# A change to a kernel

A Trainium2 kernel in raw Bass. Each change is traced through the code before it is run; then its result is given, and at the end why.

## The reference

~~~python
import numpy as np
import jax
import jax.numpy as jnp
def _softmax(x, axis=-1):
    return jax.nn.softmax(x, axis=axis)
def _gelu(x):
    return jax.nn.gelu(x, approximate=True)
def _silu(x):
    return jax.nn.silu(x)
def _sigmoid(x):
    return jax.nn.sigmoid(x)
def _layernorm(x, axis=-1, eps=1e-05):
    m = jnp.mean(x, axis=axis, keepdims=True)
    v = jnp.var(x, axis=axis, keepdims=True)
    return (x - m) / jnp.sqrt(v + eps)
def _scatter_add(tgt, idx, src, axis=0):
    return tgt.at[idx].add(src)
def _segment_sum(src, seg, n):
    return jax.ops.segment_sum(src, seg, n)
kernel_name = 'mk_hybrid_d1_jaxref_r4_621779'
def setup_inputs(seed: int=0):
    np.random.seed(seed)
    _w = jnp.asarray
    def _L0_attn_a_setup():
        import jax, jax.numpy as jnp
        import numpy as np
        NUM_HEADS = 16
        HIDDEN = 256
        HEAD_DIM = HIDDEN // NUM_HEADS
        GROUP_SIZE = 64
        def _attention(q, k, v, head_dim):
            scores = jnp.einsum('bghqd,bghkd->bghqk', q, k) / head_dim ** 0.5
            w = jax.nn.softmax(scores, axis=-1)
            return jnp.einsum('bghqk,bghkd->bghqd', w, v)
        key = jax.random.key(seed)
        k1, k2, k3 = jax.random.split(key, 3)
        hidden_states = jax.random.normal(k1, (2, 2048, HIDDEN), dtype=jnp.float32)
        w_qkv = jax.random.normal(k2, (3 * HIDDEN, HIDDEN), dtype=jnp.float32) * 0.02
        b_qkv = jax.random.normal(k3, (3 * HIDDEN,), dtype=jnp.float32) * 0.02
        return {'hidden_states': hidden_states, 'w_qkv': w_qkv, 'b_qkv': b_qkv}
    _L0_attn_a_in = _L0_attn_a_setup()
    def _L0_attn_b_setup():
        import jax, jax.numpy as jnp
        import numpy as np
        HIDDEN = 256
        HEADS = 16
        BATCH = 2
        SEQ = 512
        key = jax.random.key(seed)
        k1, k2, k3 = jax.random.split(key, 3)
        x = jax.random.normal(k1, (BATCH, SEQ, HIDDEN), dtype=jnp.float32)
        w_qkv = jax.random.normal(k2, (3 * HIDDEN, HIDDEN), dtype=jnp.float32)
        w_o = jax.random.normal(k3, (HIDDEN, HIDDEN), dtype=jnp.float32)
        return {'x': x, 'w_qkv': w_qkv, 'w_o': w_o}
    _L0_attn_b_in = _L0_attn_b_setup()
    def _L0_ffn_setup():
        import jax, jax.numpy as jnp
        import numpy as np
        key = jax.random.key(seed)
        k1, k2, k3, k4 = jax.random.split(key, 4)
        B, T, M = (4, 512, 256)
        E, F = (16, 1024)
        x = jax.random.normal(k1, (B, T, M), dtype=jnp.float32) * 0.02
        Wg = jax.random.normal(k2, (M, E), dtype=jnp.float32) * 0.02
        w1 = jax.random.normal(k3, (E, M, F), dtype=jnp.float32) * 0.02
        w2 = jax.random.normal(k4, (E, F, M), dtype=jnp.float32) * 0.02
        return {'x': x, 'Wg': Wg, 'w1': w1, 'w2': w2}
    _L0_ffn_in = _L0_ffn_setup()
    _d = {'L0_attn_a_hidden_states': _L0_attn_a_in['hidden_states'], 'L0_attn_a_w_qkv': _L0_attn_a_in['w_qkv'], 'L0_attn_a_b_qkv': _L0_attn_a_in['b_qkv'], 'L0_attn_b_w_qkv': _L0_attn_b_in['w_qkv'], 'L0_attn_b_w_o': _L0_attn_b_in['w_o'], 'L0_ffn_Wg': _L0_ffn_in['Wg'], 'L0_ffn_w1': _L0_ffn_in['w1'], 'L0_ffn_w2': _L0_ffn_in['w2']}
    _x0 = _d['L0_attn_a_hidden_states']
    _d['L0_attn_a_hidden_states'] = jax.random.normal(jax.random.fold_in(jax.random.key(seed), 1), (16, 1024, 256), dtype=_x0.dtype)
    del _x0
    return _d
def reference(L0_attn_a_hidden_states, L0_attn_a_w_qkv, L0_attn_a_b_qkv, L0_attn_b_w_qkv, L0_attn_b_w_o, L0_ffn_Wg, L0_ffn_w1, L0_ffn_w2):
    def _L0_attn_a_ref(hidden_states, w_qkv, b_qkv):
        import jax, jax.numpy as jnp
        import numpy as np
        NUM_HEADS = 16
        HIDDEN = 256
        HEAD_DIM = HIDDEN // NUM_HEADS
        GROUP_SIZE = 64
        def _attention(q, k, v, head_dim):
            scores = jnp.einsum('bghqd,bghkd->bghqk', q, k) / head_dim ** 0.5
            w = jax.nn.softmax(scores, axis=-1)
            return jnp.einsum('bghqk,bghkd->bghqd', w, v)
        b, n, _ = hidden_states.shape
        h, d, G = (NUM_HEADS, HEAD_DIM, GROUP_SIZE)
        ng = n // G
        half = G // 2
        qkv = hidden_states @ w_qkv.T + b_qkv
        qkv = qkv.reshape(b, n, 3, h, d).transpose(2, 0, 3, 1, 4)
        q, k, v = (qkv[0], qkv[1], qkv[2])
        def grp(x):
            return x.reshape(b, h, ng, G, d).transpose(0, 2, 1, 3, 4)
        q, k, v = (grp(q), grp(k), grp(v))
        q1, q2 = (q[:, :, :, :half], q[:, :, :, half:])
        k1, k2 = (k[:, :, :, :half], k[:, :, :, half:])
        v1, v2 = (v[:, :, :, :half], v[:, :, :, half:])
        q2 = jnp.roll(q2, -half, axis=2)
        k2 = jnp.roll(k2, -half, axis=2)
        v2 = jnp.roll(v2, -half, axis=2)
        out1 = _attention(q1, k1, v1, d)
        out2 = _attention(q2, k2, v2, d)
        out = jnp.concatenate([out1, out2], axis=3)
        out = jnp.concatenate([out[:, :, :, :half], jnp.roll(out[:, :, :, half:], half, axis=2)], axis=3)
        out = out.transpose(0, 2, 1, 3, 4).reshape(b, n, h * d)
        return out
    def _L0_attn_b_ref(x, w_qkv, w_o):
        import jax, jax.numpy as jnp
        import numpy as np
        HIDDEN = 256
        HEADS = 16
        BATCH = 2
        SEQ = 512
        b, s, hid = x.shape
        heads = HEADS
        d = hid // heads
        qkv = x @ w_qkv.T * hid ** (-0.5)
        qkv = qkv.reshape(b, s, 3, heads, d)
        q = jnp.transpose(qkv[:, :, 0], (0, 2, 1, 3))
        k = jnp.transpose(qkv[:, :, 1], (0, 2, 1, 3))
        v = jnp.transpose(qkv[:, :, 2], (0, 2, 1, 3))
        scores = jnp.einsum('bhqd,bhkd->bhqk', q, k) * d ** (-0.5)
        attn = jax.nn.softmax(scores, axis=-1) * (s / np.sqrt(s - 1.0))
        out = jnp.einsum('bhqk,bhkd->bhqd', attn, v) * s ** (-0.5)
        out = jnp.transpose(out, (0, 2, 1, 3)).reshape(b, s, hid)
        return out @ w_o.T * hid ** (-0.5)
    def _L0_ffn_ref(x, Wg, w1, w2):
        import jax, jax.numpy as jnp
        import numpy as np
        d = x.shape[-1]
        xr = x.reshape(-1, d)
        S = xr.shape[0]
        E = Wg.shape[1]
        C = (S + E - 1) // E
        gate = jax.nn.softmax(xr @ Wg, axis=-1)
        idx = jnp.argmax(gate, axis=1)
        gates_s = jnp.take_along_axis(gate, idx[:, None], axis=1)[:, 0]
        onehot = jax.nn.one_hot(idx, E, dtype=jnp.int32)
        loc = jnp.sum((jnp.cumsum(onehot, axis=0) - 1) * onehot, axis=1)
        valid = loc < C
        loc_pad = jnp.minimum(loc, C)
        dispatched = jnp.zeros((E, C + 1, d), dtype=x.dtype).at[idx, loc_pad].set(xr)
        dispatched = dispatched[:, :C]
        h = jax.nn.relu(jnp.einsum('ecm,emf->ecf', dispatched, w1))
        expert_out = jnp.einsum('ecf,efm->ecm', h, w2)
        gathered = expert_out[idx, jnp.minimum(loc, C - 1)]
        combined = gathered * (gates_s * valid.astype(x.dtype))[:, None]
        return combined.reshape(x.shape)
    x = L0_attn_a_hidden_states
    x = x + _L0_attn_a_ref(_layernorm(x, axis=-1), L0_attn_a_w_qkv, L0_attn_a_b_qkv)
    x = x + _L0_ffn_ref(_layernorm(x, axis=-1), L0_ffn_Wg, L0_ffn_w1, L0_ffn_w2)
    x = x + _L0_attn_b_ref(_layernorm(x, axis=-1), L0_attn_b_w_qkv, L0_attn_b_w_o)
    x = x + _L0_ffn_ref(_layernorm(x, axis=-1), L0_ffn_Wg, L0_ffn_w1, L0_ffn_w2)
    return x
_drawn_inputs = setup_inputs
def setup_inputs(seed=0):
    import zlib
    import numpy as np
    out = dict(_drawn_inputs(seed))
    spreads = {}
    factors = {}
    for name, (base, spread) in spreads.items():
        noise = np.random.default_rng([zlib.crc32(name.encode()), seed]).standard_normal(out[name].shape)
        drawn = base * np.exp(spread * noise) if base else spread * noise
        out[name] = jnp.asarray(drawn.astype(out[name].dtype))
    for name, factor in factors.items():
        out[name] = (out[name] * factor).astype(out[name].dtype)
    return out
~~~

## The kernel

This version passes the check below. Parts that the changes do not touch are left out, as marked.

~~~python
from contextlib import ExitStack
import concourse.bass as bass
from concourse import mybir
ALU = mybir.AluOpType
ACT = mybir.ActivationFunctionType
AX_X = mybir.AxisListType.X
F32 = mybir.dt.float32
F32R = mybir.dt.float32r
BF16 = mybir.dt.bfloat16
U32 = mybir.dt.uint32
EPS = 1e-5
def tools(nc, ctx, stage):
    own = []
    def sb(name, shape, dt):
        return ctx.enter_context(nc.sbuf_tensor(f"{stage}_{name}", shape, dt))
    def ps(name, shape):
        return ctx.enter_context(nc.psum_tensor(f"{stage}_{name}", shape, F32))
    def sem(name):
        own.append(nc.alloc_semaphore(f"{stage}_{name}"))
        return own[-1]
# ... lines 21 to 25 left out
def row(view, g):
    if isinstance(g, int):
        return view[g]
    letters = "a b c d e"[:2 * (len(view.shape) - 1) - 1]
    return view[bass.ds(g, 1)].rearrange(f"o {letters} -> (o {letters[0]}){letters[1:]}")
def after(eng, sem, value):
    if isinstance(value, int) and value <= 0:
        return
    eng.wait_ge(sem, value)
# ... lines 35 to 45 left out
    def __init__(self, eng, sem, per, before=0):
        self.eng, self.sem, self.per, self.before, self.n = eng, sem, per, before, 0
# ... lines 48 to 57 left out
    last = None
    products = [p for a_hi, a_lo, b_hi, b_lo in operands for p in ((a_hi, b_hi), (a_hi, b_lo), (a_lo, b_hi))]
    for n, (a, b) in enumerate(products):
        last = nc.tensor.matmul(out, a, b, start=start and n == 0, stop=stop and n == len(products) - 1, **kw)
    return last
class Shared:
    def __init__(self, nc, ctx):
        self.ident = ctx.enter_context(nc.sbuf_tensor("ident", [128, 128], F32))
# ... lines 66 to 77 left out
    def settle(self, eng):
        eng.sem_inc(self.settled, 1)
def window_attention_stage(nc, T, x, wT, bias, att):
    N, D = x.shape
    G = 512
    NG = N // G
    H, HD, W = 16, 16, 32
# ... lines 85 to 87 left out
    with ExitStack() as ctx:
        sb, ps, sem = tools(nc, ctx, "a")
        X = [sb(f"x{s}", [128, 4, D], F32) for s in range(2)]
# ... lines 91 to 101 left out
        OT = [sb(f"oT{s}", [128, 4, 128], F32) for s in range(2)]
        O = [sb(f"o{s}", [128, H, HD], F32) for s in range(2)]
# ... lines 104 to 109 left out
        rden = sb("rden", [128, H], F32)
# ... lines 111 to 119 left out
        psO = ps("psO", [128, 4, 128])
        psX = ps("psX", [128, 4, 4, 32])
        w_loaded, w_hi_ready, w_split, set_up = sem("w_loaded"), sem("w_hi_ready"), sem("w_split"), sem("set_up")
        x_loaded, att_stored = [sem("x_loaded0"), sem("x_loaded1")], [sem("att_stored0"), sem("att_stored1")]
# ... lines 124 to 128 left out
        pv_done, oT_ready, turned = sem("pv_done"), sem("oT_ready"), sem("turned")
        o_ready, o_used, dve_seq, pool_seq = sem("o_ready"), sem("o_used"), sem("dve_seq"), sem("pool_seq")
        first_keys_ready = sem("first_keys_ready")
        var_ready = sem("var_ready")
        mx_ready, rden_ready = sem("mx_ready"), sem("rden_ready")
# ... lines 134 to 394 left out
        def _(pe):
# ... lines 396 to 416 left out
            def scores(g, s, t):
# ... lines 418 to 423 left out
                for c in range(2):
                    for w in range(4):
                        tok = slice(128 * t + 32 * w, 128 * t + 32 * w + 32)
                        for r in range(2):
                            rows = slice(64 * r, 64 * r + 64)
# ... lines 429 to 431 left out
            def values(g, s, t):
                n = 4 * g + t
                if t == 0:
                    pe.wait_ge(proj_taken, 8 * g + 8)
                pe.wait_ge(pt_ready, 4 * n + 4)
                after(pe, oT_ready, n)
                for c in range(4):
                    for h in range(4):
                        last = nc.tensor.matmul(psO[32 * h:32 * h + 32, c, :], VA[s][:, t, 4 * c + h, :], PT[t % 2][:, 8 * (c % 2) + 4 * (c // 2) + h, :],
                                                start=True, stop=True)
                last.then_inc(pv_done, 1)
# ... lines 443 to 484 left out
def routing_stage(nc, T, R, stage, x, Wg, att=None, x_out=None):
    N, D = x.shape
    E, C, CH = R.E, R.C, R.columns
    TI = 8
    G = 128 * TI
# ... lines 490 to 495 left out
    XB = 3 if att is None else 2
# ... lines 497 to 499 left out
    with ExitStack() as ctx:
        sb, ps, sem = tools(nc, ctx, stage)
        X = [sb(f"x{r}", [128, TI, D], F32) for r in range(XB)]
# ... lines 503 to 539 left out
        rows = sb("rows", [128, 128], F32)
# ... lines 541 to 547 left out
        psE = ps("psE", [128, G // 4])
# ... lines 549 to 555 left out
        x_loaded = [sem(f"x_loaded{r}") for r in range(XB)]
# ... lines 557 to 590 left out
        def _(pool):
# ... lines 592 to 617 left out
            def entries(g):
# ... lines 619 to 621 left out
                for v in range(2):
                    nc.gpsimd.tensor_tensor(entry[s][:, :, v], onehot[s][:].unsqueeze(3).broadcast_to([128, TI, E, CE]),
                                            what[s][:, v].unsqueeze(2).broadcast_to([128, TI, E, CE]), ALU.mult).then_inc(entry_ready, 1)
# ... lines 625 to 630 left out
        def _(act):
            def normalise(q):
                act.wait_ge(shift_ready, q + 1)
                after(act, xT_done, q - 1)
                for t in range(TI):
                    last = nc.scalar.activation(XN[q % 2][:, t, :], XO[q % 3][:, t, :], ACT.Identity,
                                                bias=shift[q % 2][:, t:t + 1], scale=rstd[q % 2][:, t:t + 1])
                last.then_inc(xn_ready, 1)
            def take_transposed(q):
                act.wait_ge(xT_done, q + 1)
                after(act, by_expert_done, q - 1)
                nc.scalar.activation(xT[q % 2][:], psT[:], ACT.Copy).then_inc(xT_ready, 1)
            def take_by_expert(q):
                act.wait_ge(by_expert_done, q + 1)
                after(act, logits_done, q)
                nc.scalar.activation(logits_by_expert[:], psE[:], ACT.Copy).then_inc(by_expert_taken, 1)
# ... lines 647 to 657 left out
        def _(dve):
# ... lines 659 to 661 left out
            def add_attention(q):
                dve.wait_ge(x_loaded[q % XB], 16 * (q // XB + 1))
# ... lines 664 to 669 left out
            def measure(q, t):
                if t == 0:
# ... lines 672 to 674 left out
                    else:
                        dve.wait_ge(x_loaded[q % XB], 16 * (q // XB + 1))
# ... lines 677 to 683 left out
            def choose(g, ahead):
# ... lines 685 to 694 left out
                nc.vector.tensor_tensor(below[:].rearrange("p (j h) e -> p j h e", h=2), by_tile,
                                        halves(mx).unsqueeze(3).broadcast_to([128, TI // 2, 2, E]), ALU.subtract).then_inc(below_ready, 1)
# ... lines 697 to 718 left out
            def encode(g):
# ... lines 720 to 724 left out
                nc.vector.reciprocal(share[:], total[:]).then_inc(share_ready, 1)
# ... lines 726 to 739 left out
                nc.vector.tensor_tensor(what[s][:, 1], in_column[:], wide(share[:]), ALU.mult).then_inc(codes_ready, 1)
                after(dve, table_done, g - 1)
                nc.vector.tensor_tensor(in_row[s][:], rows[:].unsqueeze(1).broadcast_to([128, TI, 128]),
                                        place_row[:].unsqueeze(2).broadcast_to([128, TI, 128]), ALU.is_equal).then_inc(in_row_ready, 1)
# ... lines 744 to 819 left out
def expert_stage(nc, T, R, stage, x, w1, w2):
    N = x.shape[0]
    E, D, F = w1.shape
    C = R.C
    G = 512 if C % 1024 == 0 else C // 2
# ... lines 825 to 827 left out
    with ExitStack() as ctx:
        sb, ps, sem = tools(nc, ctx, stage)
# ... lines 830 to 847 left out
        Y = [sb(f"y{s}", [128, TI, D], F32) for s in range(2)]
        psT = ps("psT", [128, 2, 512])
        psH = [ps(f"psH{s}", [128, 512]) for s in range(2)]
        psE = [ps(f"psE{s}", [128, 4, D]) for s in range(2)]
# ... lines 852 to 859 left out
        def load_weights(sp, e):
            sp.dma_start(w1_raw[:], row(w1.rearrange("e (k p) f -> e p k f", p=128), e)).then_inc(w_loaded, 16)
            sp.dma_start(w2_raw[:], row(w2.rearrange("e (f p) d -> e p f d", p=128), e)).then_inc(w_loaded, 16)
        QUARTERS = [(w1_raw, w1_hi, w1_lo, 0), (w1_raw, w1_hi, w1_lo, 1), (w2_raw, w2_hi, w2_lo, 0), (w2_raw, w2_hi, w2_lo, 1)]
# ... lines 864 to 917 left out
        def _(act):
# ... lines 919 to 921 left out
            def split_x_hi(g, s):
                act.wait_ge(xT_done, g + 1)
                after(act, h_done, NF * (g - 1))
                nc.scalar.activation(xhi[s][:], psT[:, :, 0:G], ACT.Copy).then_inc(hi_ready, 1)
            def split_w_hi(s, e, c):
# ... lines 927 to 929 left out
                raw, hi, _, part = QUARTERS[c]
                nc.scalar.activation(quarter(hi[s], part), quarter(raw, part), ACT.Copy).then_inc(hi_written, 1)
# ... lines 932 to 950 left out
        def _(dve):
# ... lines 952 to 966 left out
            def normalise(g, q):
                dve.wait_ge(std_ready, g + 1)
                nc.vector.reciprocal(rstd[:], std[:]).then_inc(rstd_ready, 1)
                dve.wait_ge(rstd_ready, g + 1)
                after(dve, xT_done, g)
                for t in range(TI):
                    last = nc.vector.tensor_scalar(XN[:, t, :], XG[q][:, t, :], mv[:, t, 0:1], rstd[:, t:t + 1], ALU.subtract, ALU.mult)
                last.then_inc(xn_ready, 1)
# ... lines 975 to 977 left out
            def split_w_lo(s, e, c):
                dve.wait_ge(hi_written, 4 * e + c + 1)
                raw, hi, lo, part = QUARTERS[c]
# ... lines 981 to 1025 left out
            for t in range(TI):
# ... lines 1027 to 1030 left out
                nc.vector.scalar_tensor_tensor(out=Y[1][:, t, :], in0=psE[1][:, t, :], scalar=gate[q][:, t:t + 1],
                                               in1=XG[q][:, t, :], op0=ALU.mult, op1=ALU.add).then_inc(last_y_ready, 1)
# ... lines 1033 to 1075 left out
def projection_stage(nc, T, stage, x, wT, qk, v):
    N, D = x.shape
    G = 512
    NG = N // G
    H, HD = 16, 16
# ... lines 1081 to 1083 left out
    with ExitStack() as ctx:
        sb, ps, sem = tools(nc, ctx, stage)
        X = [sb(f"x{s}", [128, 4, D], F32) for s in range(2)]
# ... lines 1087 to 1103 left out
        x_loaded, qkv_stored = [sem(f"x_loaded{s}") for s in range(2)], [sem(f"qkv_stored{s}") for s in range(2)]
# ... lines 1105 to 1112 left out
        def _(sp):
            sp.dma_start(X[0][:], xg_[0, 0]).then_inc(x_loaded[0], 16)
            sp.dma_start(w_raw[:], wT.rearrange("(k p) n -> p k n", p=128)).then_inc(w_loaded, 16)
            sp.dma_start(X[1][:], xg_[1, 0]).then_inc(x_loaded[1], 16)
            def store_qkv(g, s, i):
                half = slice(G * s, G * s + G)
                sp.wait_ge(qk_lo_ready, 4 * g + 4)
                for part in range(2):
                    cs = slice(2 * part, 2 * part + 2)
                    for r, buf in ((2 * part, QKH), (2 * part + 1, QKL)):
                        sp.dma_start(row(qkb, i)[r, :, half].rearrange("(c p) n -> p c n", p=128), buf[s][:, cs, :].bitcast(F32)).then_inc(qkv_stored[s], 16)
                sp.wait_ge(v_ready, 2 * g + 2)
                sp.dma_start(row(vb[s], i), VA[s][:]).then_inc(qkv_stored[s], 16)
            def group(g, s, i):
                if next_is_there(g, 2):
                    sp.wait_ge(xn_ready, g + 1)
                    sp.dma_start(X[s][:], row(xg_[s], i + 1)).then_inc(x_loaded[s], 16)
# ... lines 1130 to 1136 left out
        def _(pool):
            for s in range(2):
                nc.gpsimd.memset(VA[s][:, :, :, HD:HD + 1], 1.0).then_inc(set_up, 1)
        @block.scalar
        def _(act):
# ... lines 1142 to 1145 left out
            def split_hi(g, s):
                act.wait_ge(xT_done, g + 1)
                after(act, v_done, 2 * g - 2)
                nc.scalar.activation(xhi[s][:], psT[:], ACT.Copy).then_inc(hi_ready, 1)
            deviation(0)
            act.wait_ge(w_loaded, 16)
            nc.scalar.activation(w_hi[:], w_raw[:], ACT.Copy).then_inc(w_hi_ready, 1)
            split_hi(0, 0)
            deviation(1)
            def group(g, s, i):
                after(act, qkv_stored[s], 80 * i)
                for c in range(4):
                    act.wait_ge(qk_done, 4 * g + c + 1)
                    nc.scalar.activation(QKH[s][:, c, :], psQ[c % 2][:], ACT.Copy, scale=D ** -0.5).then_inc(qk_hi_ready, 1)
                    if c == 2 and next_is_there(g):
                        split_hi(g + 1, 1 - s)
                for c in range(2):
                    act.wait_ge(v_done, 2 * g + c + 1)
                    nc.scalar.activation(VA[s][:, :, 2 * c:2 * c + 2, 0:HD].rearrange("p h t d -> p t h d"),
                                         psV[c][:].rearrange("p t (h d) -> p t h d", h=H), ACT.Copy, scale=D ** -0.5).then_inc(v_ready, 1)
# ... lines 1166 to 1169 left out
        def _(dve):
            def measure(g, s, i):
                dve.wait_ge(x_loaded[s], 16 * (i + 1))
# ... lines 1173 to 1182 left out
            def normalise(g, s):
                dve.wait_ge(std_ready, g + 1)
                nc.vector.reciprocal(rstd[:], std[:]).then_inc(rstd_ready, 1)
                dve.wait_ge(rstd_ready, g + 1)
                after(dve, xT_done, g - 1)
                for t in range(4):
                    last = nc.vector.tensor_scalar(XN[s][:, t, :], X[s][:, t, :], mv[:, t, 0:1], rstd[:, t:t + 1],
                                                   ALU.subtract, ALU.mult)
                last.then_inc(xn_ready, 1)
# ... lines 1192 to 1203 left out
            def group(g, s, i):
                for c in range(4):
                    dve.wait_ge(qk_hi_ready, 4 * g + c + 1)
                    nc.vector.scalar_tensor_tensor(out=QKL[s][:, c, :], in0=psQ[c % 2][:], scalar=D ** -0.5,
                                                   in1=QKH[s][:, c, :].bitcast(F32), op0=ALU.mult, op1=ALU.subtract).then_inc(qk_lo_ready, 1)
# ... lines 1209 to 1219 left out
        def _(pe):
            def transposes(g, s):
                pe.wait_ge(xn_ready, g + 1)
                after(pe, lo_ready, g)
                for t in range(4):
                    for k in range(2):
                        last = nc.tensor.transpose(psT[:, k, 128 * t:128 * t + 128], XN[s][:, t, 128 * k:128 * k + 128], T.ident[:])
# ... lines 1227 to 1229 left out
            def group(g, s, i):
# ... lines 1231 to 1237 left out
                for c in range(2):
                    after(pe, v_ready, 2 * g + c - 1)
                    for t in range(2):
                        tok = slice(256 * c + 128 * t, 256 * c + 128 * t + 128)
                        last = three_pass(nc, psV[c][:, t, :], [(xhi[s][:, k, tok], xlo[s][:, k, tok], w_hi[:, k, 2 * D:], w_lo[:, k, 2 * D:])
# ... lines 1243 to 1249 stand in the diff
    H, HD = 16, 16
    PB = H // 2
    NP = B * PB
    KC = S // 128
# ... lines 1254 to 1263 stand in the diff
        K = [sb(f"k{j}", [128, S], F32R) for j in range(4)]
        V = [sb(f"v{j}", [128, 2, 2, KC // 2, HD + 1], F32) for j in range(4)]
        P = sb("p", [128, 4 * KC, 512], F32)
        best = [sb(f"best{s}", [128, 2, 2, KC], F32) for s in range(2)]
        mx = [sb(f"mx{s}", [128, 2 * KC], F32) for s in range(2)]
        nm = [sb(f"nm{s}", [2 * KC, 128], F32) for s in range(2)]
# ... lines 1270 to 1277 stand in the diff
        X = [sb(f"x{n}", [128, D], F32) for n in range(PB)]
        Y = [sb(f"y{n}", [128, D], F32) for n in range(PB)]
        w_raw = sb("w_raw", [128, 2, D], F32)
        w_hi = sb("w_hi", [128, 2, D], F32R)
        w_lo = sb("w_lo", [128, 2, D], F32R)
        psM = [ps(f"psM{s}", [128, 2, 512]) for s in range(2)]
        psE = ps("psE", [128, 3, 512])
        psO = ps("psO", [128, 512])
        w_loaded, w_hi_ready, w_ready = sem("w_loaded"), sem("w_hi_ready"), sem("w_ready")
        ones_ready = [sem(f"ones_ready{a}") for a in range(2)]
        end_hi_ready, end_lo_ready, end_y_ready = sem("end_hi_ready"), sem("end_lo_ready"), sem("end_y_ready")
        qk_loaded = [sem(f"qk_loaded{j}") for j in range(4)]
        v_loaded = [sem(f"v_loaded{j}") for j in range(4)]
        max_loaded = [sem(f"max_loaded{j}") for j in range(4)]
        x_loaded = [sem(f"x_loaded{n}") for n in range(PB)]
        y_stored = [sem(f"y_stored{n}") for n in range(PB)]
# ... lines 1294 to 1308 stand in the diff
            return isinstance(p, int) and p <= 0
        def batches(pair):
            for b in range(B):
                for pb in range(PB):
                    pair(b * PB + pb, pb, b)
        def ahead(pp, pb, i):
            return (pp + 1, (pb + 1) % 4, i + LEAD) if i < KC - LEAD else (pp + 2, (pb + 2) % 4, i + LEAD - KC)
        def turn_of(pp, pb, b, n):
            return b * 2 + (pb + n) // 4
        def turned_unit(pp, pb):
            return pp - 4, (pb + 4) % 8 // 4, pb % 4
        def out_unit(pp, pb, b):
            return pp - 9, (b - 1, pb - 1) if pb > 0 else (b - 2, PB - 1)
        def has_turned(pp):
            return not (isinstance(pp, int) and pp < 4)
        def has_out(pp):
            return not (isinstance(pp, int) and pp < 9)
        def load_queries(eng, pp, j):
            for a in range(2):
                r = 64 * a
                eng.dma_start(Q[j][r:r + 32, :].bitcast(F32), row(qkp, pp)[a, 0:2]).then_inc(qk_loaded[j], 16)
                eng.dma_start(Q[j][r + 32:r + 48, :].bitcast(F32), row(qkp, pp)[a, 0]).then_inc(qk_loaded[j], 16)
        def load_keys(eng, pp, j):
            for a in range(2):
# ... lines 1333 to 1335 left out
                eng.dma_start(K[j][r:r + 16, :].bitcast(F32), row(qkp, pp)[a, 2]).then_inc(qk_loaded[j], 16)
                eng.dma_start(K[j][r + 16:r + 48, :].bitcast(F32), row(qkp, pp)[a, 2:4]).then_inc(qk_loaded[j], 16)
        def load_values(eng, pp, j):
            eng.dma_start(V[j][:].rearrange("p s x k w -> p s (x k w)"), vp[pp % PB, pp // PB]).then_inc(v_loaded[j], 16)
        @block.sync
        def _(sp):
# ... lines 1342 to 1345 left out
            def load_max(pp, j):
                sp.wait_ge(nm_lo_ready, pp + 1)
                for a in range(2):
                    r = 64 * a + QROW
# ... lines 1350 to 1365 stand in the diff
            sp.dma_start(w_raw[:], woT.rearrange("(k p) n -> p k n", p=128)).then_inc(w_loaded, 16)
            load_max(0, 0)
            for n in range(PB):
                load_x(0, n)
            def pair(pp, pb, b):
                if there(pp + 3):
                    after(sp, e_done, pp * NG)
                    T.settle(sp)
# ... lines 1374 to 1385 stand in the diff
            for n in range(PB):
                sp.wait_ge(y_stored[n], 16 * B)
        @block.gpsimd
        def _(pool):
            for j in range(4):
                nc.gpsimd.memset(K[j][96:128, :].bitcast(F32), 1.0).then_inc(ones_ready[1], 1)
            def split_max(p, j, turn_before):
                s = j % 2
                pool.wait_ge(nm_ready, p + 1)
                after(pool, max_loaded[(j + 2) % 4], turn_before * 64)
                T.settle(pool)
                nc.gpsimd.tensor_copy(nm_hi[s][:], nm[s][:]).then_inc(nm_hi_ready, 1)
                pool.wait_ge(nm_hi_ready, p + 1)
# ... lines 1399 to 1405 stand in the diff
                nc.gpsimd.tensor_copy(oT_hi[:, k, span], oT[slot][:]).then_inc(xo_hi_ready, 1)
                pool.wait_ge(xo_hi_ready, u + 1)
                T.settle(pool)
                nc.gpsimd.tensor_tensor(oT_lo[:, k, span], oT[slot][:], oT_hi[:, k, span].bitcast(F32), ALU.subtract).then_inc(xo_lo_ready, 1)
            def add_x(u, b, n):
                pool.wait_ge(x_loaded[n], 16 * b + 16)
                T.settle(pool)
                pool.wait_ge(y_scaled, u + 1)
                T.settle(pool)
                nc.gpsimd.tensor_tensor(Y[n][:], Y[n][:], X[n][:], ALU.add).then_inc(y_ready, 1)
# ... lines 1416 to 1428 left out
        def _(act):
# ... lines 1430 to 1434 left out
            nc.scalar.activation(w_hi[:], w_raw[:], ACT.Copy).then_inc(w_hi_ready, 1)
            def take_max(p, j):
                act.wait_ge(mT_done, p + 1)
                after(act, nm_lo_ready, p - 1)
                nc.scalar.activation(nm[j % 2][:], psE[0:2 * KC, 2, 0:128], ACT.Copy, scale=-1.0).then_inc(nm_ready, 1)
            def exps(pp, g):
                u, n = GROUPS[g]
                act.wait_ge(e_done, NG * pp + g + 1)
                if (u + n - 1) % 4 < n:
                    after(act, pv_done, KC * (pp - 1) + (u + n - 1) // 4 + 1)
                src = psE[:, 0:2, :] if n == 2 else psE[:, 2:3, :]
# ... lines 1446 to 1457 stand in the diff
                nc.scalar.activation(Y[n][:], bank[:, 0:256], ACT.Copy, scale=OUT_SCALE).then_inc(y_scaled, 1)
            take_max(0, 0)
            def pair(pp, pb, b):
                for g in range(NG):
                    if g == VALUES_AT and not first(pp):
                        take_values(pp - 1)
                    if g == OUT_AT and has_out(pp):
                        u, (ub, n) = out_unit(pp, pb, b)
# ... lines 1466 to 1481 stand in the diff
                dve.wait_ge(m_done, 16 * mp + 2 * qt + h + 1)
                nc.vector.reduce_max(best[j % 2][:, h, :, qt], psM[h][:], AX_X).then_inc(m_taken, 1)
                if qt == KC - 1 and h == 1:
                    dve.wait_ge(m_taken, 16 * mp + 16)
# ... lines 1486 to 1500 stand in the diff
            for m in range(2 * (KC + LEAD)):
                maximum(m // 16, m // 16, m % 16 // 2, m % 2)
            dve.wait_ge(w_hi_ready, 1)
            nc.vector.tensor_tensor(w_lo[:], w_raw[:], w_hi[:].bitcast(F32), ALU.subtract).then_inc(w_ready, 1)
            def pair(pp, pb, b):
                for i in range(KC):
                    mp, j, qt = ahead(pp, pb, i)
# ... lines 1508 to 1521 stand in the diff
                dve.wait_ge(x_loaded[n], 16 * B)
                dve.wait_ge(y_stored[n], 16 * (B - 1))
                nc.vector.scalar_tensor_tensor(out=Y[n][:], in0=psE[:, (n + 1) % 3, 0:256], scalar=OUT_SCALE, in1=X[n][:],
                                               op0=ALU.mult, op1=ALU.add).then_inc(end_y_ready, 1)
        @block.tensor
        def _(pe):
            def scores_by_query(mp, j, turn, qt, h, lead=0):
                if qt == 0 and h == 0:
                    pe.wait_ge(qk_loaded[j], (turn + 1) * 128)
                after(pe, m_taken, 16 * mp + 2 * qt + h - 1)
                for a in (lead, 1 - lead):
                    r = slice(64 * a, 64 * a + QROW)
                    last = nc.tensor.matmul(psM[h][:, a, :], Q[j][r, 128 * qt:128 * qt + 128], K[j][r, 512 * h:512 * h + 512],
                                            start=True, stop=True)
                last.then_inc(m_done, 1)
            def max_rows(p, j):
                pe.wait_ge(mx_ready, p + 1)
                nc.tensor.transpose(psE[0:2 * KC, 2, 0:128], mx[j % 2][:], T.ident[:]).then_inc(mT_done, 1)
            def scores_by_key(pp, j, turn, g):
# ... lines 1541 to 1544 left out
                for u in range(u0, u0 + n):
                    kc, half, a = u // 4, u // 2 % 2, u % 2
                    r = slice(64 * a, 64 * a + MROW)
                    last = nc.tensor.matmul(psE[:, u - u0 if n == 2 else 2, :], K[j][r, 128 * kc:128 * kc + 128],
                                            Q[j][r, 512 * half:512 * half + 512], start=True, stop=True)
                last.then_inc(e_done, 1)
# ... lines 1551 to 1557 stand in the diff
                        last = nc.tensor.matmul(psO[32 * q:32 * q + HD + 1, 256 * a:256 * a + 256], V[j][:, kc // 4, a, kc % 4, :],
                                                P[:, 4 * kc + 2 * (q // 2) + a, 256 * (q % 2):256 * (q % 2) + 256],
# ... lines 1560 to 1575 stand in the diff
                if b == B - 1:
                    pe.wait_ge(xo_lo_ready, PB * b + 4)
                    pe.wait_ge(end_lo_ready, n // 2 + 1)
                else:
                    pe.wait_ge(xo_lo_ready, PB * b + 5 + n // 2)
                tok = slice(128 * n, 128 * n + 128)
                three_pass(nc, bank[:, 0:256], [(oT_hi[:, k, tok], oT_lo[:, k, tok], w_hi[:, k, :], w_lo[:, k, :])
                                                for k in range(2)]).then_inc(wo_done, 1)
            for m in range(2 * (KC + LEAD)):
# ... lines 1585 to 1589 left out
            def pair(pp, pb, b):
                def query(m, g):
                    mp, mj, qt = ahead(pp, pb, m // 2)
                    if there(mp):
                        scores_by_query(mp, mj, turn_of(pp, pb, b, 1 if m // 2 < KC - LEAD else 2), qt, m % 2,
                                        (GROUPS[g][0] + GROUPS[g][1]) % 2)
                def key(g):
                    if g == OUT_AT and has_out(pp):
# ... lines 1598 to 1605 stand in the diff
                        values(pp - 1, (pb - 1) % 4, kc, heads)
                def output():
                    if has_out(pp):
# ... lines 1609 to 1643 stand in the diff
                after(pe, end_y_ready, n - 2)
                project_out(B - 1, n, psE[:, (n + 1) % 3, :])
def hybrid_kernel(nc, x, wqkv_aT, bqkv_a, wqkv_bT, woT, wg, w1, w2, out):
    N, D = x.shape
    H, S = 16, 1024
    NH = N // S * H
# ... lines 1650 to 1655 stand in the diff
        R = Router(nc, ctx, N)
        window_attention_stage(nc, T, x, wqkv_aT, bqkv_a, att)
# ... lines 1658 to 1664 stand in the diff
           L0_ffn_w1, L0_ffn_w2):
    import numpy as np
    import concourse.bacc as bacc
    from concourse.bass_utils import run_bass_kernel_spmd
    shape = L0_attn_a_hidden_states.shape
    arrays = {
# ... lines 1671 to 1674 left out
        "woT": np.ascontiguousarray(np.asarray(L0_attn_b_w_o).T),
# ... lines 1676 to 1685 left out
~~~

## The check

Each version is built for the chip and then run in the instruction-level simulator with its race detector on. The run must end, and the outputs must be finite and agree with the reference within bounds. A version can fail by a data race, a semaphore race, a deadlock, NaN or inf, wrong values, a read of memory that it has not written, or a refusal by the build. The simulator fills memory that was never written with NaN and refuses most reads of bytes that still belong to an earlier tile.

## Change 1, to the kernel above

~~~diff
--- before.py
+++ after.py
@@ -1243,7 +1243,7 @@
                                                                 for k in range(2)])
                     last.then_inc(v_done, 1)
             groups(pe, NG, group)
-def attention_stage(nc, T, stage, x, qk, v, woT, out):
+def attention_stage(nc, T, stage, x, qk, v, ot, woT, out):
     N, D = x.shape
     S = 1024
     B = N // S
@@ -1254,10 +1254,11 @@
     QROW, MROW = 48, 50
     NG = 21
     OUT_SCALE = S / float(S - 1) ** 0.5 * S ** -0.5 * D ** -0.5
-    xb = x.rearrange("(b p q c) d -> b c q p d", q=4, c=2, p=128)
-    ob = out.rearrange("(b q c p) d -> b c q p d", q=4, c=2, p=128)
+    xb = x.rearrange("(b p n) d -> b n p d", n=KC, p=128)
+    ob = out.rearrange("(b n p) d -> b n p d", n=KC, p=128)
     qkp = qk.rearrange("r (u x) d n -> u x r d n", x=2)
     vp = v.rearrange("b p s (u x) k w -> u b p s (x k w)", x=2)
+    rows = ot.rearrange("(b k i) a (m w) c -> b k m (i a) w c", k=2, i=4, m=4)
     with ExitStack() as ctx:
         sb, ps, sem = tools(nc, ctx, stage)
         Q = [sb(f"q{j}", [128, S], F32R) for j in range(4)]
@@ -1270,8 +1271,10 @@
         nm_hi = [sb(f"nm_hi{s}", [2 * KC, 128], F32R) for s in range(2)]
         nm_lo = [sb(f"nm_lo{s}", [2 * KC, 128], F32R) for s in range(2)]
         OT = sb("oT", [128, 512], F32)
-        rden = sb("rden", [128, 2, KC], F32)
-        O = sb("o", [128, KC, D], F32)
+        raw = [sb(f"raw{s}", [128, 256], F32) for s in range(2)]
+        den = [sb(f"den{s}", [128, 256], F32) for s in range(2)]
+        end_raw = sb("end_raw", [128, S], F32)
+        end_den = sb("end_den", [128, S], F32)
         oT = [sb(f"ofT{s}", [128, 256], F32) for s in range(2)]
         oT_hi = sb("oT_hi", [128, 2, S], F32R)
         oT_lo = sb("oT_lo", [128, 2, S], F32R)
@@ -1294,15 +1297,18 @@
         m_done, m_taken, mx_ready, mT_done = sem("m_done"), sem("m_taken"), sem("mx_ready"), sem("mT_done")
         nm_ready, nm_hi_ready, nm_lo_ready = sem("nm_ready"), sem("nm_hi_ready"), sem("nm_lo_ready")
         e_done, p_ready, pv_done = sem("e_done"), sem("p_ready"), sem("pv_done")
-        oT_ready, t_done, o_ready, rden_ready = sem("oT_ready"), sem("t_done"), sem("o_ready"), sem("rden_ready")
-        xo_done, xo_taken, xo_hi_ready, xo_lo_ready = sem("xo_done"), sem("xo_taken"), sem("xo_hi_ready"), sem("xo_lo_ready")
+        oT_ready, oT_stored, rden_ready, ofT_ready = sem("oT_ready"), sem("oT_stored"), sem("rden_ready"), sem("ofT_ready")
+        unit_loaded = [sem(f"unit_loaded{s}") for s in range(2)]
+        end_loaded = [sem(f"end_loaded{m}") for m in range(4)]
+        end_rden_ready, end_oT_ready = sem("end_rden_ready"), sem("end_oT_ready")
+        xo_hi_ready, xo_lo_ready = sem("xo_hi_ready"), sem("xo_lo_ready")
         values_clear = sem("values_clear")
         wo_done, y_scaled, y_ready = sem("wo_done"), sem("y_scaled"), sem("y_ready")
         block = ctx.enter_context(nc.Block())
         GROUPS = [(3 * g // 2, 2) if g % 2 == 0 else ((3 * g + 1) // 2, 1) for g in range(NG)]
         HOLDS = [next(g for g in range(NG) if GROUPS[g][0] + GROUPS[g][1] > u) for u in range(4 * KC)]
         LEAD = 5
-        OUT_AT, MAX_AT, VALUES_AT, NORM_AT = 1, 11, 3, 3
+        OUT_AT, MAX_AT, VALUES_AT, INVERT_AT = 1, 13, 3, 10
         def there(p, end=NP):
             return not (isinstance(p, int) and p >= end)
         def first(p):
@@ -1350,16 +1356,27 @@
                     sp.dma_start(Q[j][r:r + 1, :].bitcast(F32), nm_hi[j % 2][KC * a:KC * a + KC, :].bitcast(F32)).then_inc(max_loaded[j], 16)
                     sp.dma_start(Q[j][r + 1:r + 2, :].bitcast(F32), nm_lo[j % 2][KC * a:KC * a + KC, :].bitcast(F32)).then_inc(max_loaded[j], 16)
             def load_x(b, n):
-                sp.dma_start(X[n][:], row(xb, b)[n // 4, n % 4]).then_inc(x_loaded[n], 16)
+                sp.dma_start(X[n][:], row(xb, b)[n]).then_inc(x_loaded[n], 16)
             def store_out(u, b, n):
                 if u <= NP - 9:
                     sp.wait_ge(y_ready, u + 1)
                 else:
                     sp.wait_ge(end_y_ready, n + 1)
                 T.settle(sp)
-                sp.dma_start(row(ob, b)[n // 4, n % 4], Y[n][:]).then_inc(y_stored[n], 16)
+                sp.dma_start(row(ob, b)[n], Y[n][:]).then_inc(y_stored[n], 16)
                 if there(b + 1, B):
                     load_x(b + 1, n)
+            def store_values(p):
+                sp.wait_ge(oT_ready, p + 1)
+                T.settle(sp)
+                sp.dma_start(ot[p].rearrange("a r c -> r a c"), OT[:].rearrange("r (a c) -> r a c", a=2)).then_inc(oT_stored, 16)
+            def load_unit(u, slot, b, k, m, needed):
+                sp.wait_ge(oT_stored, 16 * needed)
+                T.settle(sp)
+                after(sp, ofT_ready, u - 1)
+                T.settle(sp)
+                sp.dma_start(raw[slot][:], rows[b, k, m][:, 0:HD, :]).then_inc(unit_loaded[slot], 16)
+                sp.dma_start(den[slot][:], rows[b, k, m][:, HD:HD + 1, :].broadcast_to([8, HD, 256])).then_inc(unit_loaded[slot], 16)
             load_queries(sp, 0, 0)
             load_queries(sp, 1, 1)
             load_pair(2, 2)
@@ -1374,12 +1391,23 @@
                     after(sp, pv_done, pp * KC)
                     T.settle(sp)
                     load_pair(pp + 3, (pb + 3) % 4)
+                if not first(pp):
+                    store_values(pp - 1)
+                if has_turned(pp):
+                    u, k, m = turned_unit(pp, pb)
+                    load_unit(u, pb % 2, b if pb >= 4 else b - 1, k, m, PB * b + 4 if pb >= 4 else PB * b)
                 if there(pp + 1):
                     load_max(pp + 1, (pb + 1) % 4)
                 if has_out(pp):
                     u, (ub, n) = out_unit(pp, pb, b)
                     store_out(u, ub, n)
             batches(pair)
+            store_values(NP - 1)
+            sp.wait_ge(oT_stored, 16 * NP)
+            for m in range(4):
+                span = slice(256 * m, 256 * m + 256)
+                sp.dma_start(end_den[:, span], rows[B - 1, 1, m][:, HD:HD + 1, :].broadcast_to([8, HD, 256])).then_inc(end_loaded[m], 16)
+                sp.dma_start(end_raw[:, span], rows[B - 1, 1, m][:, 0:HD, :]).then_inc(end_loaded[m], 16)
             store_out(NP - 9, B - 2, PB - 1)
             for n in range(PB):
                 store_out(PB * B - PB + n, B - 1, n)
@@ -1399,7 +1427,12 @@
                 nc.gpsimd.tensor_tensor(nm_lo[s][:], nm[s][:], nm_hi[s][:].bitcast(F32), ALU.subtract).then_inc(nm_lo_ready, 1)
             def split_out(u, slot, k, m, b):
                 span = slice(256 * m, 256 * m + 256)
-                pool.wait_ge(xo_taken, u + 1)
+                pool.wait_ge(rden_ready, u + 1)
+                T.settle(pool)
+                after(pool, xo_lo_ready, u - 1)
+                T.settle(pool)
+                nc.gpsimd.tensor_tensor(oT[slot][:], raw[slot][:], den[slot][:], ALU.mult).then_inc(ofT_ready, 1)
+                pool.wait_ge(ofT_ready, u + 1)
                 T.settle(pool)
                 after(pool, wo_done, PB * (b - 1) + 2 * m + 2)
                 T.settle(pool)
@@ -1446,12 +1479,8 @@
                 nc.scalar.activation(P[:, u:u + n, :], src, ACT.Exp, scale=HD ** -0.5).then_inc(p_ready, 1)
             def take_values(p):
                 act.wait_ge(pv_done, KC * p + KC)
-                after(act, t_done, p)
+                after(act, oT_stored, 16 * p)
                 nc.scalar.activation(OT[:], psO[:], ACT.Copy).then_inc(oT_ready, 1)
-            def take_out(u, slot, bank):
-                act.wait_ge(xo_done, u + 1)
-                after(act, xo_lo_ready, u - 1)
-                nc.scalar.activation(oT[slot][:], bank[:, 128:384], ACT.Copy).then_inc(xo_taken, 1)
             def scale_y(u, b, n, bank):
                 act.wait_ge(wo_done, u + 1)
                 after(act, y_stored[n], 16 * b)
@@ -1466,16 +1495,14 @@
                         scale_y(u, ub, n, psE[:, 2, :])
                     if g == MAX_AT and there(pp + 1):
                         take_max(pp + 1, (pb + 1) % 4)
-                    if g == MAX_AT and has_turned(pp):
-                        take_out(pp - 4, pb % 2, psE[:, 2, :])
                     exps(pp, g)
             batches(pair)
             take_values(NP - 1)
             scale_y(NP - 9, B - 2, PB - 1, psE[:, 0, :])
             act.wait_ge(wo_done, PB * (B - 1))
             for m in range(4):
-                act.wait_ge(xo_done, NP - 3 + m)
-                nc.scalar.activation(oT_hi[:, 1, 256 * m:256 * m + 256], psM[m // 2][:, m % 2, 128:384], ACT.Copy).then_inc(end_hi_ready, 1)
+                act.wait_ge(end_oT_ready, m + 1)
+                nc.scalar.activation(oT_hi[:, 1, 256 * m:256 * m + 256], end_raw[:, 256 * m:256 * m + 256], ACT.Copy).then_inc(end_hi_ready, 1)
         @block.vector
         def _(dve):
             def maximum(mp, j, qt, h):
@@ -1486,15 +1513,15 @@
                     after(dve, mT_done, mp - 1)
                     nc.vector.tensor_tensor(mx[j % 2][:], best[j % 2][:, 0].rearrange("p a q -> p (a q)"),
                                             best[j % 2][:, 1].rearrange("p a q -> p (a q)"), ALU.max).then_inc(mx_ready, 1)
-            def normalise(p, pb, b):
-                dve.wait_ge(t_done, p + 1)
-                tv = psO[:].rearrange("p (a t w) -> p a t w", a=2, t=KC)
-                nc.vector.reciprocal(rden[:], tv[:, :, :, HD]).then_inc(rden_ready, 1)
-                dve.wait_ge(rden_ready, p + 1)
-                if pb % 4 == 0:
-                    after(dve, xo_taken, PB * b + pb - 4)
-                nc.vector.tensor_tensor(O[:, :, 32 * pb:32 * pb + 32].rearrange("p t (a d) -> p a t d", a=2), tv[:, :, :, 0:HD],
-                                        rden[:].unsqueeze(3).broadcast_to([128, 2, KC, HD]), ALU.mult).then_inc(o_ready, 1)
+            def invert(u, slot):
+                dve.wait_ge(unit_loaded[slot], 32 * (u // 2 + 1))
+                nc.vector.reciprocal(den[slot][:], den[slot][:]).then_inc(rden_ready, 1)
+            def divide_end(m):
+                span = slice(256 * m, 256 * m + 256)
+                dve.wait_ge(end_loaded[m], 32)
+                nc.vector.reciprocal(end_den[:, span], end_den[:, span]).then_inc(end_rden_ready, 1)
+                dve.wait_ge(end_rden_ready, m + 1)
+                nc.vector.tensor_tensor(end_raw[:, span], end_raw[:, span], end_den[:, span], ALU.mult).then_inc(end_oT_ready, 1)
             for j in range(4):
                 nc.vector.memset(K[j][32:64, :].bitcast(F32), 1.0).then_inc(ones_ready[0], 1)
             nc.vector.memset(psO[:], 0.0).then_inc(values_clear, 1)
@@ -1508,14 +1535,16 @@
                     for h in range(2):
                         if there(mp):
                             maximum(mp, j, qt, h)
-                        if 2 * i + h == NORM_AT and not first(pp):
-                            normalise(pp - 1, (pb - 1) % PB, b if pb > 0 else b - 1)
+                        if 2 * i + h == INVERT_AT and has_turned(pp):
+                            invert(pp - 4, pb % 2)
             batches(pair)
-            normalise(NP - 1, PB - 1, B - 1)
+            divide_end(0)
             for m in range(4):
+                if m < 3:
+                    divide_end(m + 1)
                 span = slice(256 * m, 256 * m + 256)
                 dve.wait_ge(end_hi_ready, m + 1)
-                nc.vector.tensor_tensor(oT_lo[:, 1, span], psM[m // 2][:, m % 2, 128:384], oT_hi[:, 1, span].bitcast(F32),
+                nc.vector.tensor_tensor(oT_lo[:, 1, span], end_raw[:, span], oT_hi[:, 1, span].bitcast(F32),
                                         ALU.subtract).then_inc(end_lo_ready, 1)
             for n in range(PB):
                 dve.wait_ge(wo_done, PB * (B - 1) + n + 1)
@@ -1551,7 +1580,7 @@
             def values(pp, j, kc, heads=(0, 1)):
                 pe.wait_ge(p_ready, NG * pp + HOLDS[4 * kc + 2 + heads[-1]] + 1)
                 if kc == 0 and heads[0] == 0:
-                    after(pe, o_ready, pp)
+                    after(pe, oT_ready, pp)
                     pe.wait_ge(v_loaded[j], 16 * (pp // 4) + 16)
                 for a in heads:
                     for q in range(4):
@@ -1560,16 +1589,6 @@
                                                 start=kc == 0 and a == 0, stop=kc == KC - 1, skip_group_check=True)
                 if heads[-1] == 1:
                     last.then_inc(pv_done, 1)
-            def turn_values(p):
-                pe.wait_ge(oT_ready, p + 1)
-                for c in range(4):
-                    last = nc.tensor.transpose(psO[:, 128 * c:128 * c + 128], OT[:, 128 * c:128 * c + 128], T.ident[:])
-                last.then_inc(t_done, 1)
-            def turn_out(k, m, needed, bank):
-                pe.wait_ge(o_ready, needed)
-                for t in range(2):
-                    last = nc.tensor.transpose(bank[:, 128 + 128 * t:256 + 128 * t], O[:, 2 * m + t, 128 * k:128 * k + 128], T.ident[:])
-                last.then_inc(xo_done, 1)
             def project_out(b, n, bank):
                 if b == 0 and n == 0:
                     pe.wait_ge(w_ready, 1)
@@ -1598,8 +1617,6 @@
                         pe.wait_ge(y_scaled, pp - 8)
                     if g == MAX_AT and there(pp + 1):
                         pe.wait_ge(nm_ready, pp + 2)
-                    if g == MAX_AT and has_turned(pp):
-                        pe.wait_ge(xo_taken, pp - 3)
                     scores_by_key(pp, pb % 4, turn_of(pp, pb, b, 0), g)
                 def last_values(kc, heads=(0, 1)):
                     if not first(pp):
@@ -1609,35 +1626,26 @@
                         pe.wait_ge(p_ready, NG * pp - 1)
                         u, (ub, n) = out_unit(pp, pb, b)
                         project_out(ub, n, psE[:, 2, :])
-                def turns():
+                def next_max_rows():
                     pe.wait_ge(p_ready, NG * pp + MAX_AT - 1)
-                    if has_turned(pp):
-                        u, k, m = turned_unit(pp, pb)
-                        turn_out(k, m, PB * b + 4 if pb >= 4 else PB * b, psE[:, 2, :])
                     if there(pp + 1):
                         max_rows(pp + 1, (pb + 1) % 4)
-                output(), query(0, -1), key(0), last_values(6)
-                query(1, 0), query(2, 0), key(1), key(2), last_values(7)
-                key(3), query(3, 3), key(4)
-                if not first(pp):
-                    turn_values(pp - 1)
-                key(5), query(4, 5), query(5, 5), key(6), values(pp, pb % 4, 0)
-                key(7), query(6, 7), key(8), values(pp, pb % 4, 1)
-                key(9), query(7, 9), key(10), query(8, 10), turns(), values(pp, pb % 4, 2, (0,))
-                query(9, 10), key(11), key(12), values(pp, pb % 4, 2, (1,))
-                values(pp, pb % 4, 3, (0,)), query(10, 12), key(13), query(11, 13), key(14), values(pp, pb % 4, 3, (1,))
+                output(), query(0, -1), key(0), query(1, 0), last_values(6)
+                query(2, 0), key(1), key(2), last_values(7)
+                key(3), query(3, 3), query(4, 3), key(4), values(pp, pb % 4, 0)
+                key(5), key(6), query(5, 6), values(pp, pb % 4, 1, (0,))
+                key(7), query(6, 7), key(8), values(pp, pb % 4, 1, (1,))
+                query(7, 8), key(9), query(8, 9), key(10), values(pp, pb % 4, 2)
+                key(11), query(9, 11), key(12), query(10, 12), next_max_rows(), values(pp, pb % 4, 3, (0,))
+                query(11, 12), key(13), key(14), values(pp, pb % 4, 3, (1,))
                 values(pp, pb % 4, 4, (0,)), key(15), query(12, 15), key(16), values(pp, pb % 4, 4, (1,))
-                key(17), query(13, 17), query(14, 17), key(18), key(19), values(pp, pb % 4, 5)
+                key(17), query(13, 17), key(18), query(14, 18), key(19), values(pp, pb % 4, 5)
                 key(20), query(15, 20)
             batches(pair)
             for kc in range(6, KC):
                 values(NP - 1, (NP - 1) % 4, kc)
             pe.wait_ge(p_ready, NG * NP)
             project_out(B - 2, PB - 1, psE[:, 0, :])
-            turn_values(NP - 1)
-            pe.wait_ge(m_taken, 16 * NP)
-            for m in range(4):
-                turn_out(1, m, NP, psM[m // 2][:, m % 2, :])
             for n in range(PB):
                 if n == 2:
                     pe.wait_ge(y_scaled, NP - 8)
@@ -1650,6 +1658,7 @@
     def scratch(name, shape, dt=F32):
         return nc.dram_tensor(f"scratch_{name}", shape, dt, kind="Internal").ap()
     att, x1 = scratch("att", [N // S, 2, S, D // 2]), scratch("x1", [N, D])
+    ot = scratch("ot", [NH // 2, 2, 128, 256])
     qk, v = scratch("qk", [4, NH, 16, S]), scratch("v", [N // S, 128, 2, H, 4, 17])
     with ExitStack() as ctx:
         T = Shared(nc, ctx)
@@ -1658,7 +1667,7 @@
         routing_stage(nc, T, R, "r1", x, wg, att, x1)
         expert_stage(nc, T, R, "e1", x1, w1, w2)
         projection_stage(nc, T, "cp", x1, wqkv_bT, qk, v)
-        attention_stage(nc, T, "at", x1, qk, v, woT, out)
+        attention_stage(nc, T, "at", x1, qk, v, ot, woT, out)
         routing_stage(nc, T, R, "r2", out, wg)
         expert_stage(nc, T, R, "e2", out, w1, w2)
 def kernel(L0_attn_a_hidden_states, L0_attn_a_w_qkv, L0_attn_a_b_qkv, L0_attn_b_w_qkv, L0_attn_b_w_o, L0_ffn_Wg,
~~~

### Trace

1. Hunks in order.
 - `attention_stage` gains `ot`. `xb`, `ob` become `b n p d` views. `rows` is a view of `ot`.
 - `rden` and `O` go. `raw[2]`, `den[2]` [128,256] and `end_raw`, `end_den` [128,1024] arrive.
 - Semaphores `t_done, o_ready, xo_done, xo_taken` go. `oT_stored, ofT_ready, unit_loaded[2], end_loaded[4], end_rden_ready, end_oT_ready` arrive. `MAX_AT` goes 11 to 13, and `INVERT_AT` is 10.
 - SP: `store_values`, `load_unit`, the end loads.
 - Pool: `split_out` multiplies `raw` by `den`.
 - ACT: `take_values` waits on `oT_stored`; `take_out` goes; the end copies read `end_raw`.
 - DVE: `invert` and `divide_end` replace `normalise`.
 - PE: both turning functions go; the pair order is rewritten.
 - `hybrid_kernel`: DRAM scratch `ot` [128,2,128,256].

2. Token order. Is the new `n` the same token as before? The old transposes put OT column 256a+128x+p, row 32q+w, at tile t=4x+q, so tile n was token tile 2q+x; `xb` used row 8p+2q+c with c=n//4, q=n%4. Now unit m is quarter q in its own order, so oT column 256m+128x+p is tile n=2m+x. `(b p n)` gives x row 8p+n, and `(b n p)` gives out row 128n+p. Both agree with the old pairing. `project_out` asks for unit n//2, which is m. Closed.

3. Feature order. `rows` is [16,2,4,8,32,256]. Stride of i is 65536 and of a is 32768 with count 2, so `(i a)` merges. Partition 16(2i+a)+d of `raw` becomes feature 128k+16(2i+a)+d, as the old `O[:, :, 32*pb:...]` arranged as `(a d)`. `den` repeats row w=16, the V ones column, over 16 partitions. The Trainium skill's page "DMA: Bandwidth & Descriptors" lets a source repeat, only a destination may not. A [128,256] tile against [8,16,256] has equal counts, like `Q[j][r:r + 32, :]` from a [2,16,S] slice. Partitions are dim 0 on the SBUF side. Closed.

4. OT and `ot`. Can ACT overwrite OT while it is being stored? `take_values(p)` waits `after(act, oT_stored, 16 * p)`: stores 0..p-1 landed. p=0 needs none; p=1 needs 16; p=127 needs 2032. Store p waits `oT_ready` p+1, so store p is issued only after store p-1 landed. Two stores never share the semaphore in flight, which is the hazard the same skill page warns of, so 16·n means exactly the first n stores.

5. `ot` read after write. At pp=4, `store_values(3)` precedes `load_unit(0, 0, 0, 0, 0, 4)`, which waits 64: pairs 0..3 landed. At pp=8 (b=1, pb=0): u=4, k=1, batch 0, needed 8; `store_values(7)` was just issued, wait 128. At pp=9 needed is still 8 while store 8 is in flight; it writes ot[8], the load reads ot[4..7]. At pp=127: u=123, k=0, m=3, needed 124. The end loads wait 16*NP. Closed.

6. `raw`, `den` reuse. Slot pb%2 equals u%2, since u=pp-4. `after(sp, ofT_ready, u - 1)` means Pool's product of u-2 is complete. It had waited `rden_ready`, so DVE's in-place reciprocal is complete as well. DVE waits `unit_loaded[slot]` 32*(u//2+1): 32 for u=0 and u=1, 64 for u=2, 1984 for u=123; both DMAs of a unit must be whole, and the next pair on the slot is issued only afterwards. Pool's `oT[slot]` write waits `xo_lo_ready` u-1, so unit u-2's readers finished. The copy waits `ofT_ready` u+1. Pool touches only SBUF.

7. psO. `values(pp, kc=0)` waits `oT_ready` pp, so ACT has read the earlier pair. Without transposes, rows 17..31 of each quadrant keep the memset zeros: the skill's PSUM page says a start clears bits and not data, and inactive partitions are left untouched. So the whole-bank copy into OT is finite. The line that waits `values_clear` is left out and no removed line held it. Does head a=1 accumulate stale sums? Start at kc=0, a=0 clears the bank for that quadrant, and a=1 then overwrites. Closed.

8. psE bank 2. `max_rows` now waits p_ready 21pp+12, i.e. exps 0..11, and g=11 is the last reader of bank 2 before it. ACT's `take_max` sits before `exps(13)`, and key(13) waits `nm_ready` pp+2. Key(12) uses banks 0 and 1. `mx_ready` for pp+1 follows query 5, issued before key(7). No collision and no cycle.

9. PE order. Keys 0..20 and queries 0..15 each appear once, ascending. Values against keys: kc=0 needs unit 3, group 2, after key 4; kc=1 group 4, after key 6; kc=2 unit 11, group 7, after key 10; kc=3 units 14 and 15, groups 9 and 10, after keys 12 and 14; kc=4 group 12; kc=5 unit 23, group 15, after key 19. Chunks 6 and 7 run in the next pair. `pv_done` still rises once per kc, by `heads[-1] == 1`.

10. Deadlock through SP and DVE? In pair pp, `invert` follows maximum 10 and needs SP's `load_unit`, which needs ACT's `take_values(pp-1)` at g=3, fed by `last_values(7)` before key(3). PE can issue queries 11 and 12 regardless (query 12 needs maximum 10). No return path.
 Pool at pp=8b+7 (k=0, m=3) waits `wo_done` 8b, produced by `output()` at pp=8b+8. That projection needs `xo_lo_ready` 8b, the units through pp=8b+3, and p_ready 21pp-1; neither needs Pool's blocked unit. If SP stalls there in `load_max` or `store_out`, it has already issued `store_values` and `load_unit` for that pair. Pool's call order is left out; either order closes.

11. End. PE finishes kc 6 and 7, ACT takes pair 127, SP stores it and loads four quarters; `end_loaded[m]` reaches 32 by two DMAs. `divide_end` waits its own reciprocal by `end_rden_ready`. ACT first waits `wo_done` PB*(B-1), then `end_oT_ready` m+1 before writing `oT_hi`; DVE's subtraction waits `end_hi_ready` m+1, which orders `end_raw` and the old `oT_lo` readers. `divide_end(m + 1)` touches other columns. PE waits `end_lo_ready` n//2+1. Bank 0 reuse at n=2 keeps its `y_scaled` wait. With psM out of the end, the removed `m_taken` wait guards nothing.

12. Space: removed 8192+64 bytes, added 4096+8192, net 4032 per partition. The printed tiles of the stage come to about 158 KiB, against about 208 usable; left-out shared tiles prevent a full total.

13. No fault found. The riskiest new access is the DRAM round trip through `ot`; `sp.wait_ge(oT_stored, 16 * needed)` with ACT's one-store-at-a-time wait closes it. The remaining doubt is unprinted Pool and setup lines. The forecast is a pass.

Verdict before the run: it passes the check (chance of passing: 85 in 100).

### Result

The version passed the check. It also gave the right result on a Trainium2 chip.

## Why change 1 passed

A near version gave wrong values:

~~~text
output 0 (16, 1024, 256): relative error 1.765e-01 (under 2e-2 is asked for); farthest at (0, 762, 164): 2.255824089050293 for -1.5067259073257446
~~~

From that version to this one:

~~~diff
--- before.py
+++ after.py
@@ -1255,6 +1255,6 @@
     NG = 21
     OUT_SCALE = S / float(S - 1) ** 0.5 * S ** -0.5 * D ** -0.5
-    xb = x.rearrange("(b p q c) d -> b c q p d", q=4, c=2, p=128)
-    ob = out.rearrange("(b q c p) d -> b c q p d", q=4, c=2, p=128)
+    xb = x.rearrange("(b p n) d -> b n p d", n=KC, p=128)
+    ob = out.rearrange("(b n p) d -> b n p d", n=KC, p=128)
     qkp = qk.rearrange("r (u x) d n -> u x r d n", x=2)
     vp = v.rearrange("b p s (u x) k w -> u b p s (x k w)", x=2)
@@ -1357,5 +1357,5 @@
                     sp.dma_start(Q[j][r + 1:r + 2, :].bitcast(F32), nm_lo[j % 2][KC * a:KC * a + KC, :].bitcast(F32)).then_inc(max_loaded[j], 16)
             def load_x(b, n):
-                sp.dma_start(X[n][:], row(xb, b)[n // 4, n % 4]).then_inc(x_loaded[n], 16)
+                sp.dma_start(X[n][:], row(xb, b)[n]).then_inc(x_loaded[n], 16)
             def store_out(u, b, n):
                 if u <= NP - 9:
@@ -1364,5 +1364,5 @@
                     sp.wait_ge(end_y_ready, n + 1)
                 T.settle(sp)
-                sp.dma_start(row(ob, b)[n // 4, n % 4], Y[n][:]).then_inc(y_stored[n], 16)
+                sp.dma_start(row(ob, b)[n], Y[n][:]).then_inc(y_stored[n], 16)
                 if there(b + 1, B):
                     load_x(b + 1, n)
~~~

The riskiest place is the tile order. In `psO`, quarter q of the query positions sits on partitions 32q and up, and `rows` makes m that quarter, so `oT` column 256m+c is position 256m+c. `project_out` takes columns 128n to 128n+127, so tile n now holds positions 128n+p. These belong to x row 8p+n and out row 128n+p, which `xb` and `ob` with `(b p n)` and `(b n p)` give. The rule comes from the code.

The near version kept `(b p q c)` with `[n // 4, n % 4]`. The removed `turn_values` needed that order, because it left tile 2q+x at slot 4x+q. Without that turn, tile n was added to x of tile 2(n%4)+n//4 and stored there. Only n=0 and n=7 map to themselves; six of eight tiles received another tile's attention. X and out moved together, so the residual stayed right and the values stayed finite, as in the message. Its farthest row, 762, is in tile 5, which received tile 6. How far the second routing enlarged that error is not run.

The DRAM round trip through `ot` is held separately by `sp.wait_ge(oT_stored, 16 * needed)` with `after(act, oT_stored, 16 * p)`.

The trace in hindsight. The forecast was right. Step 2 decided it: it derived "tile n=2m+x" and matched both views to it, exactly the lines in which the near version differs. Recounted and agreeing: waits of 64, 128 and 1984, the 2032 of the last take, needed 124 at pair 127, the key groups, and 4032 bytes of growth. Step 7 left the `values_clear` wait open, step 10 the Pool call order, and step 12 the shared tiles; those lines are not printed. The pass settles that the space fits and that the order used does not hang in this run.

To carry over. When a change removes a transpose or a reshuffle between producer and consumer, derive which row each tile index now names, and check that every load and store view indexed by that tile was changed with it.
